# A change to a kernel

A Trainium2 kernel in raw Bass. Each change is traced through the code before it is run; then its result is given, and at the end why.

## The inputs

From the reference program:

~~~python
kernel_name = 'mk_decoder_preln_d1_seqx_r4_2af991'
~~~

The reference program's inputs, by name, type and shape:

~~~text
x: float32 [4, 512, 512]
ctx_2048: float32 [4, 64, 512]
L0_attn_Wq: float32 [2048, 512]
L0_attn_Wk: float32 [2048, 512]
L0_attn_Wv: float32 [2048, 512]
L0_attn_Wa: float32 [16, 512]
L0_attn_Wb: float32 [16, 512]
L0_attn_Wg: float32 [2048, 512]
L0_attn_Wo: float32 [512, 2048]
L0_attn_cw_q: float32 [2048, 4]
L0_attn_cb_q: float32 [2048]
L0_attn_cw_k: float32 [2048, 4]
L0_attn_cb_k: float32 [2048]
L0_attn_cw_v: float32 [2048, 4]
L0_attn_cb_v: float32 [2048]
L0_attn_A_log: float32 [16]
L0_attn_dt_bias: float32 [16]
L0_attn_norm_w: float32 [2048]
L0_xattn_Wq: float32 [512, 512]
L0_xattn_bq: float32 [512]
L0_xattn_Wkv: float32 [512, 1024]
L0_xattn_bkv: float32 [1024]
L0_xattn_Wp: float32 [512, 512]
L0_xattn_bp: float32 [512]
L0_ffn_ln1_w: float32 [512]
L0_ffn_ln2_w: float32 [512]
L0_ffn_wq: float32 [512, 2048]
L0_ffn_wk: float32 [512, 512]
L0_ffn_wv: float32 [512, 512]
L0_ffn_wo: float32 [2048, 512]
L0_ffn_qnorm_w: float32 [2048]
L0_ffn_knorm_w: float32 [512]
L0_ffn_router_w: float32 [512, 8]
L0_ffn_router_bias: float32 [8]
L0_ffn_wg: float32 [8, 512, 256]
L0_ffn_wu: float32 [8, 512, 256]
L0_ffn_wd: float32 [8, 256, 512]
~~~

## The kernel

This version passes the check below. Parts that the changes do not touch are left out, as marked.

~~~python
from contextlib import ExitStack
import concourse.bass as bass
from concourse import mybir
ALU = mybir.AluOpType
ACT = mybir.ActivationFunctionType
AX = mybir.AxisListType
F32 = mybir.dt.float32
F32R = mybir.dt.float32r
BF16 = mybir.dt.bfloat16
P = 128
B, SEQ, DIM = 4, 512, 512
TOK = B * SEQ
TILES = TOK // P
KT = DIM // P
CH = SEQ // P
# ... lines 16 to 30 left out
def bc(col, n):
    return col.unsqueeze(2).to_broadcast([col.shape[0], col.shape[1], n])
# ... lines 33 to 37 left out
    def sem(name):
        held.append(nc.alloc_semaphore(f"{prefix}_{name}"))
        return held[-1]
# ... lines 41 to 47 left out
def front(nc, x_dram, ctx_dram, X, A, const_dram, parts, ptab, wo, wraw, kf, vi, vs, rows_dram):
    with ExitStack() as ctx:
        sem = semaphores(nc, ctx, "fr")
        def sb(n, s, d=F32):
            return ctx.enter_context(nc.sbuf_tensor(f"fr_{n}", s, d))
        G2 = 2 * HEADS
        cst = sb("cst", [P, 3 * P])
        ident = cst[:, C_ID:C_ID + P]
        ones = sb("ones", [P, P])
        xnT = sb("xnT", [P, KT, TOK])
        xt = sb("xt", [P, 2, CH, DIM])
# ... lines 59 to 71 left out
        gsh = [P, B, CH, HEADS]
        z, az, rz, ez, lz = (sb(n, gsh) for n in ("z", "az", "rz", "ez", "lz"))
        beta = sb("beta", gsh)
        sums = sb("sums", [P, HEADS, TILES])
        rows = sb("rows", [P, 2, P])
# ... lines 77 to 85 left out
        Z = [ctx.enter_context(nc.psum_tensor(f"fr_Z{k}", [P, DIM], F32)) for k in range(8)]
        psT = Z[0:2]
# ... lines 88 to 96 left out
        cx_in, wk_in, wv_in, bias_in, w_in = (sem(x) for x in ("cx_in", "wk_in", "wv_in", "bias_in", "w_in"))
# ... lines 98 to 102 left out
        summed, sums_turned, rows_ready, rows_out = sem("summed"), sem("sums_turned"), sem("rows_ready"), sem("rows_out")
        cx_turned, cxT_ready, k_sum, v_sum, kf_taken, step = (sem(x) for x in ("cxt", "cxT", "ksum", "vsum", "kf", "step"))
# ... lines 105 to 108 left out
            def load_x(b):
                sp.dma_start(xt[:, b % 2], x_dram[b * SEQ:(b + 1) * SEQ, :].rearrange("(t p) d -> p t d", p=P)).then_inc(x_in[b % 2], 16)
# ... lines 111 to 254 left out
            def then(ins):
                n[0] += 1
                ins.then_inc(step, 1)
                dve.wait_ge(step, n[0])
# ... lines 259 to 353 left out
SB = 16
BK = B * (P // SB)
# ... lines 356 to 359 left out
def delta_heads(nc, xn_parts, A, const_dram, ptab, wo, wraw, osq, og_dram, lo_dram, images_dram, rows_dram):
    with ExitStack() as ctx:
        sem = semaphores(nc, ctx, "gd")
        def sb(n, s, d=F32):
            return ctx.enter_context(nc.sbuf_tensor(f"gd_{n}", s, d))
        cst = sb("cst", [P, 3 * P])
        ident, later, levels = cst[:, 0:P], cst[:, P:2 * P], cst[:, 2 * P:3 * P]
# ... lines 367 to 389 left out
        diag, row_sums, gap, D = (wo[:, 3, s * BN:(s + 1) * BN].rearrange("p (b t) -> p b t", b=B) for s in range(4))
# ... lines 391 to 397 left out
        R = sb("R", [P, B, P])
# ... lines 399 to 406 left out
        blank = sb("blank", [BK, SB, SB])
# ... lines 408 to 417 left out
        cst_in, w_in, image_in, wo_in = sem("cst_in"), sem("w_in"), sem("image_in"), sem("wo_in")
# ... lines 419 to 433 left out
        y_sum, y_ready, wup, w_ready, tup, t_next = (sem(x) for x in ("ysum", "y", "wup", "w", "tup", "t"))
# ... lines 435 to 442 left out
        STEPS = SB - 1
        def slots(eng, slot):
            slot(-1, 1, False, False, False, True, True)
            slot(-1, 2, False, False, True, True, True)
            slot(-1, 3, False, True, True, True, True)
            with eng.Fori(0, LAST) as i:
                for c in range(CH):
                    slot(i, c, True, True, True, True, True)
            for c in range(CH):
                slot(LAST, c, True, c < CH - 1, c < CH - 2, c < CH - 3, False)
# ... lines 453 to 476 left out
            def store(i, c):
                sp.wait_ge(og_ready, i * CH + c + 2)
                dst = og_dram[bass.ds(i * P, P), :].rearrange("p (b c t) -> p c b t", b=B, c=CH)[:, c]
                sp.dma_start(dst, og[:, c % 2, :].rearrange("p (b t) -> p b t", b=B)).then_inc(og_out[c % 2], 16)
# ... lines 481 to 1037 left out
def delta_out(nc, A, X, x_dram, const_dram, osq, wo, kf, vi, vs, wp, kbd, vq, bqb, bpb, xres, rstd, mean, og_dram):
    with ExitStack() as ctx:
        sem = semaphores(nc, ctx, "go")
        def sb(n, s, d=F32):
            return ctx.enter_context(nc.sbuf_tensor(f"go_{n}", s, d))
        ident = sb("ident", [P, P])
# ... lines 1044 to 1048 left out
        rs = sb("rs", [P, B, CH])
# ... lines 1050 to 1055 left out
        psY = [ctx.enter_context(nc.psum_tensor(f"go_psY{k}", [P, DIM], F32)) for k in range(2)]
        cst_in, eps_set, tile_in, x_in, xw_in = sem("cst_in"), sem("eps_set"), [sem("tile_in0"), sem("tile_in1")], sem("x_in"), sem("xw_in")
        turned, w_lead, copied, root_done, rs_ready = (sem(x) for x in ("turned", "w_lead", "copied", "root", "rs"))
        lead, rest, y_sum, y_ready = (sem(x) for x in ("lead", "rest", "y_sum", "y_ready"))
# ... lines 1060 to 1066 left out
        def tiles(eng, slot):
            for s in range(2):
                slot(s, 0, s, True)
            with eng.Fori(1, TILES // 2 - 1) as i:
                for s in range(2):
                    slot(i * 2 + s, i, s, True)
            slot(TILES - 2, TILES // 2 - 1, 0, True)
            slot(TILES - 1, TILES // 2 - 1, 1, False)
# ... lines 1075 to 1080 left out
        def _(sp):
            def load(t, s):
                sp.dma_start(ogt[:, s], og_tiles[:, :, bass.ds(t * P, P)]).then_inc(tile_in[s], 16)
# ... lines 1084 to 1099 left out
        def _(pool):
# ... lines 1101 to 1105 left out
            for j in range(GH):
                rows = slice(j * XD, (j + 1) * XD)
                nc.gpsimd.tensor_copy(kbd[rows, 0, :, j * KEYS:(j + 1) * KEYS], kT[rows, :, :]).then_inc(part_ready, 1)
            pool.wait_ge(part_ready, GH)
            for j in range(GH):
                rows = slice(j * XD, (j + 1) * XD)
# ... lines 1112 to 1229 left out
def stage_attn(nc, I, const_dram, wo, kf, vi, vs, osq, og_dram, lo_dram, images_dram, rows_dram):
    A = {k[len("L0_attn_"):]: v for k, v in I.items() if k.startswith("L0_attn_")}
    X = {k[len("L0_xattn_"):]: v for k, v in I.items() if k.startswith("L0_xattn_")}
    with ExitStack() as ctx:
        parts = [ctx.enter_context(nc.sbuf_tensor(f"xn_{n}", [P, KT, TOK], F32R)) for n in ("lead", "rest")]
        ptab = ctx.enter_context(nc.sbuf_tensor("ptab", [P, HEADS, PW], F32))
        wraw = wo[:, 0, :].rearrange("p (j n) -> p j n", j=4)
# ... lines 1237 to 1244 stand in the diff
GH = XH // GR
QMAX, PMAX, SMIN = 127.0, 255.0, 1e-8
LN_PMAX = 5.541263545158426
def cross_tiles(nc, X, const_dram, xres, rstd, mean, wp, kbd, vq, bqb, bpb, ahead, xs_dram, out_dram):
    with ExitStack() as ctx:
        sem = semaphores(nc, ctx, "xt")
        def sb(n, s, d=F32):
            return ctx.enter_context(nc.sbuf_tensor(f"xt_{n}", s, d))
        ident = sb("ident", [P, P])
        identb = sb("identb", [P, P], BF16)
        wq = sb("wq", [P, KT, DIM])
        xt = sb("xt", [P, 2, DIM])
# ... lines 1257 to 1270 left out
        sums = sb("sums", [P, 2, XH])
        rec = sb("rec", [P, XH])
# ... lines 1273 to 1279 stand in the diff
        psT = ctx.enter_context(nc.psum_tensor("xt_T", [P, DIM], F32))
        psQ = ctx.enter_context(nc.psum_tensor("xt_Q", [P, DIM], F32))
        psTb = psT[:, :].bitcast(BF16)
        ahead_in = sem("ahead_in")
        blank_set, blank_out = sem("blank_set"), sem("blank_out")
        wq_in = sem("wq_in")
        ident_in, ident_ready, out_done = sem("ident_in"), sem("identb"), [sem("out0"), sem("out1")]
# ... lines 1287 to 1290 left out
        rec_ready, o_ready, o_turned, oT_ready, y_sum, bias_ready, y_ready, st_ready = (
# ... lines 1292 to 1294 left out
        def tiles(eng, slot):
            last = TILES - 1
            slot(0, 0, 0, last)
            with eng.Fori(0, (TILES - 4) // 2) as i:
                slot(i * 2 + 1, i, 1, 3)
                slot(i * 2 + 2, i + 1, 0, 3)
            for t in range(TILES - 3, TILES):
                slot(t, t // 2, t % 2, last - t)
        def first(t):
            return isinstance(t, int) and t == 0
        @block.sync
        def _(sp):
            sp.dma_start(ident[:, :], const_dram[:, C_ID:C_ID + P]).then_inc(ident_in, 16)
            sp.dma_start(wq[:, :, :], X["Wq"].rearrange("(k p) n -> p k n", p=P)).then_inc(wq_in, 16)
            for dst, src in ahead:
# ... lines 1310 to 1321 stand in the diff
                sp.wait_ge(out_done[s], 16 + 8 * TILES)
        @block.gpsimd
        def _(pool):
            def fetch(t, par):
                nc.gpsimd.tensor_tensor(xt[:, par, :], xres[:, bass.ds(t, 1), :].rearrange("p o d -> p (o d)"), bpb[:, :], ALU.add).then_inc(bias_ready, 1)
            def slot(t, i, s, left):
                if left > 0:
# ... lines 1329 to 1334 stand in the diff
        @block.tensor
        def _(pe):
# ... lines 1337 to 1592 left out
EXPERTS, INNER = 8, 256
# ... lines 1594 to 1599 left out
def self_project(nc, F, x_dram, const_dram, rope_dram, weights, xn_dram, qk_dram, v_dram, qk_last):
    with ExitStack() as ctx:
        sem = semaphores(nc, ctx, "sp")
        def sb(n, s, d=F32):
            return ctx.enter_context(nc.sbuf_tensor(f"sp_{n}", s, d))
# ... lines 1605 to 1607 left out
        ident = sb("ident", [P, P])
# ... lines 1609 to 1612 left out
        xt = sb("xt", [P, 2, DIM])
        xn = sb("xn", [P, 2, DIM])
        hn = sb("hn", [P, DIM])
        hT = sb("hT", [P, KT, P])
# ... lines 1617 to 1639 left out
        q_sum, k_sum, v_sum, sq_done, ss_done, root_q, root_k, rq_ready, rk_ready = (
            sem(x) for x in ("qsum", "ksum", "vsum", "sq", "ss", "rootq", "rootk", "rq", "rk"))
# ... lines 1642 to 1647 left out
        def tiles(eng, slot):
            for c in range(CH):
                slot(c, 0, c, c == 0, CH)
            with eng.Fori(1, B - 1) as b:
                for c in range(CH):
                    slot(b * CH + c, b, c, False, CH)
            for c in range(CH):
                slot(TILES - CH + c, B - 1, c, False, CH - 1 - c)
# ... lines 1656 to 1659 left out
            def load(b, c):
                sp.dma_start(xt[:, c % 2, :], rows(x_dram, b, c)).then_inc(x_in[c % 2], 16)
# ... lines 1662 to 1695 left out
        def _(pe):
# ... lines 1697 to 1721 left out
            def second(t):
# ... lines 1723 to 1932 left out
class Route:
    def __init__(self, nc, ctx):
        def sb(n, s, d=F32):
            return ctx.enter_context(nc.sbuf_tensor(f"ro_{n}", s, d))
# ... lines 1937 to 1945 stand in the diff
        self.ms, self.rs, self.eps, self.half = sb("ms", [P, CH]), sb("rs", [P, CH]), sb("eps", [P, CH]), sb("half", [P, CH])
# ... lines 1947 to 1952 stand in the diff
        self.pick = sb("pick", [P, 2, TILES, EXPERTS])
# ... lines 1954 to 1959 stand in the diff
    then(nc.vector.tensor_scalar(R.ex[:], R.ex[:], 1.0, None, ALU.add))
    then(nc.vector.reciprocal(R.sig[:, R.tiles(r), :], R.ex[:]))
    then(nc.vector.tensor_tensor(R.key[:], R.sig[:, R.tiles(r), :], R.per_expert(R.rb[:, :]), ALU.add))
def pick_expert(nc, then, R, r, turn):
# ... lines 1964 to 1974 stand in the diff
        to = R.off[:, i + 1, :] if i + 1 < CH else R.count[:, :]
        then(nc.vector.tensor_tensor(to, R.off[:, i, :], totals[:, i, :], ALU.add))
    then(nc.vector.tensor_tensor(R.place[:, R.tiles(r), :], R.off[:], within, ALU.add))
def expert_rows(nc, then, R, r):
    then(nc.vector.tensor_tensor(R.key[:], R.place[:, R.tiles(r), :], R.per_expert(R.first_row[:, :]), ALU.add))
# ... lines 1980 to 1986 stand in the diff
            return ctx.enter_context(nc.sbuf_tensor(f"sa_{n}", s, d))
        ident, xt = R.ident, R.x1
# ... lines 1989 to 1997 left out
        sums = sb("sums", [P, 2, CH])
# ... lines 1999 to 2005 left out
        def part(buffer, h, rest):
# ... lines 2007 to 2015 left out
        y_sum, x1_ready = sem("ysum"), sem("x1")
        route_in, set_up, sq_done, eps_added, rs_ready, h2_ready, h_turned, hT_ready, logits, ex_done = (
# ... lines 2018 to 2023 stand in the diff
            return bass.ds(b * SEQ, SEQ)
        @block.sync
        def _(sp):
            def load_queries(b, g, lo=0, hi=QG, done=None):
                hs = slice(g * QG + lo, g * QG + hi)
                sp.dma_start(qT[:, hs, :], qk_dram[bass.ds(b, 1), hs].rearrange("o h p t -> p (o h) t")).then_inc(done or q_in[g], 16)
            def load_keys(b, lo=0, hi=KV, done=k_in):
                sp.dma_start(kT[:, lo:hi, :], qk_dram[bass.ds(b, 1), HEADS + lo:HEADS + hi].rearrange("o h p t -> p (o h) t")).then_inc(done, 16)
            def load_values(b):
# ... lines 2033 to 2056 stand in the diff
            sp.dma_start(neg[:, :], const_dram[:, C_NEG:C_NEG + P]).then_inc(cst_in, 16)
            load_keys(0, 1, KV)
# ... lines 2059 to 2075 left out
        def _(pe):
            def scores(b, h):
# ... lines 2078 to 2081 left out
                for r, (bank, tiles) in enumerate(S_BANKS):
                    pe.wait_ge(exp_done, n * 3 + r + 1)
                    for i, col in tiles:
                        w = (i + 1) * P
                        rows = slice(i * P, (i + 1) * P)
# ... lines 2087 to 2131 left out
            for b in range(B):
# ... lines 2133 to 2147 left out
                for h in range(HEADS):
# ... lines 2149 to 2160 left out
                    if b >= 1:
# ... lines 2162 to 2169 left out
                            turn_rows(b - 1, 2)
                            turn_rows(b - 1, 3)
# ... lines 2172 to 2178 stand in the diff
            def exps(n, par):
                for r, (bank, tiles) in enumerate(S_BANKS):
# ... lines 2181 to 2201 left out
            def lead_o(b, h):
# ... lines 2203 to 2206 left out
                nc.scalar.copy(part(o_parts, h, 0), qT[:, h, :]).then_inc(leads, 1)
            def square(r, i):
                if i == 0 and r == 0:
                    act.wait_ge(qk_last, 16)
# ... lines 2211 to 2220 stand in the diff
                if b == 0:
                    act.wait_ge(k_first, 16)
# ... lines 2223 to 2256 left out
        def _(pool):
# ... lines 2258 to 2263 left out
            for h in range(HEADS):
# ... lines 2265 to 2271 left out
                nc.gpsimd.tensor_tensor(wo_parts[1][:, h, :], raw, wo_parts[0][:, h, :].bitcast(F32), ALU.subtract).then_inc(wo_ready, 1)
            pool.wait_ge(set_up, 2 * EXPERTS + 3)
            for r in range(B - 1):
                pool.wait_ge(sq_done, (r + 1) * CH)
# ... lines 2276 to 2281 stand in the diff
                        n = r * CH + i
                        nc.gpsimd.indirect_dma_start(xs_dram, bass.IndirectOffsetOnAxis(R.row_i[:, j, n:n + 1], 0), R.h2[:, i, :], None).then_inc(R.sent, 16)
        @block.vector
        def _(dve):
# ... lines 2286 to 2326 left out
            def then(ins):
                done[0] += 1
                ins.then_inc(step, 1)
                dve.wait_ge(step, done[0])
# ... lines 2331 to 2336 left out
            def batch(b, more):
# ... lines 2338 to 2348 left out
                for h in range(2, HEADS):
                    rest_o(b, h)
                    if b >= 1:
# ... lines 2352 to 2377 stand in the diff
                    split(b + 1)
                dve.wait_ge(x_in, b * 16 + 16)
                for i in range(CH):
                    dve.wait_ge(y_sum, b * CH + i + 1)
                    nc.vector.tensor_tensor(xt[:, i, :], Bk[Y_BANKS[i]][:, :], xt[:, i, :], ALU.add).then_inc(x1_ready, 1)
            split(0)
# ... lines 2384 to 2409 stand in the diff
        owner = sb("owner", [P, MT])
# ... lines 2411 to 2444 stand in the diff
        def _(sp):
            for e in range(EXPERTS):
# ... lines 2447 to 2484 stand in the diff
            pool.wait_ge(order_set, 1)
            nc.gpsimd.tensor_copy(order[:, :], order_i[:, :]).then_inc(order_set, 1)
            pool.wait_ge(sq_done, CH)
# ... lines 2488 to 2510 stand in the diff
                nc.scalar.activation(squares[:, i, :], R.x1[:, i, :], ACT.Square, scale=DIM ** -0.5, accum_out=R.ms[:, i:i + 1]).then_inc(sq_done, 1)
            act.wait_ge(R.sent, 16 * 2 * CH * last)
# ... lines 2513 to 2526 stand in the diff
                    act.wait_ge(a_ready, j)
                nc.scalar.activation(sg[:, :], psG[j % 2][:, 0:INNER], ACT.Silu).then_inc(silu_done, 1)
# ... lines 2529 to 2532 left out
        def _(pe):
# ... lines 2534 to 2542 left out
            mm.then_inc(logits, 1)
            pe.wait_ge(chosen, 1)
# ... lines 2545 to 2555 stand in the diff
                if j >= 2:
                    pe.wait_ge(y_ready, j - 1)
# ... lines 2558 to 2591 left out
        def _(dve):
            n = [0]
            def then(ins):
# ... lines 2595 to 2602 stand in the diff
                then(nc.vector.tensor_scalar(count[:, :], count[:, :], MAGIC, MAGIC, ALU.add, ALU.subtract))
                then(nc.vector.tensor_copy(used[:, 0, :], count[:, :]))
                for l, d in enumerate((1, 2, 4)):
# ... lines 2606 to 2609 left out
                then(nc.vector.tensor_tensor(after[:], used[:, 1].unsqueeze(1).to_broadcast(msh), bc(order[:, :], EXPERTS), ALU.is_le))
                then(nc.vector.tensor_reduce(owner[:, :], after[:], AX.X, ALU.add))
# ... lines 2612 to 2638 stand in the diff
                                        R.ln2[:, :].unsqueeze(2).to_broadcast([P, KT, P]), ALU.mult).then_inc(h_weighed, 1)
            dve.wait_ge(ex_done, 1)
            score_keys(nc, then, R, last)
            pick_expert(nc, then, R, last, 0)
# ... lines 2643 to 2655 stand in the diff
                    dve.wait_ge(gu_sum, j - 1)
                nc.vector.tensor_tensor(hT[:, j % 2], psT[j % 2][:, :].rearrange("p (k n) -> p k n", k=KT),
                                        R.ln2[:, :].unsqueeze(2).to_broadcast([P, KT, P]), ALU.mult).then_inc(hT_ready, 1)
# ... lines 2659 to 2662 left out
            for j in range(MT):
                if j + 1 < MT:
                    copy_rows(j + 1)
                dve.wait_ge(silu_done, j + 1)
# ... lines 2667 to 2683 stand in the diff
def stage_self(nc, I, x_dram, const_dram, rope_dram, weights, xn_dram, qk_dram, v_dram, qk_last):
    F = {k[len("L0_ffn_"):]: v for k, v in I.items() if k.startswith("L0_ffn_")}
    self_project(nc, F, x_dram, const_dram, rope_dram, weights, xn_dram, qk_dram, v_dram, qk_last)
def build(nc, I, out):
# ... lines 2688 to 2696 stand in the diff
    A = {k[len("L0_attn_"):]: v for k, v in I.items() if k.startswith("L0_attn_")}
    X = {k[len("L0_xattn_"):]: v for k, v in I.items() if k.startswith("L0_xattn_")}
    outer = ExitStack()
    qk_last = semaphores(nc, outer, "qk")("last")
    with ExitStack() as ctx:
        held = ctx.enter_context(ExitStack())
        def kept(n, s, d=F32):
            return held.enter_context(nc.sbuf_tensor(f"x_{n}", s, d, side="right"))
# ... lines 2705 to 2717 left out
        cross_tiles(nc, X, I["const"], xres, rstd, mean, wp, kbd, vq, bqb, bpb, ahead, xs_dram, xb_dram)
        held.close()
        stage_self(nc, I, xb_dram, I["const"], I["rope"], weights, xn_dram, qk_dram, v_dram, qk_last)
# ... lines 2721 to 2728 stand in the diff
    r = np.arange(P)
# ... lines 2730 to 2748 left out
def kernel(**inputs):
# ... lines 2750 to 2753 left out
    arrays, I = {}, {}
    def give(name, a):
        arrays[f"in_{name}"] = a
        I[name] = nc.dram_tensor(f"in_{name}", a.shape, mybir.dt.from_np(a.dtype), kind="ExternalInput").ap()
# ... lines 2758 to 2766 left out
    got = run(nc, [arrays], core_ids=[0]).results[0]["out"]
    return got.reshape(B, SEQ, DIM)
~~~

## The check

Each version is built for the chip and then run in the instruction-level simulator with its race detector on. The run must end, and the outputs must be finite and agree with the reference within bounds. A version can fail by a data race, a semaphore race, a deadlock, NaN or inf, wrong values, a read of memory that it has not written, or a refusal by the build. The simulator fills memory that was never written with NaN and refuses most reads of bytes that still belong to an earlier tile. The race detector takes semaphore waits and drains, with what follows from them, as order. Queue order serves between TensorE's matmuls and transposes, except in the row-tile case below; on another engine it does not order a compute instruction's write after an earlier compute instruction's read, whatever the distance. It also counts as data races, when nothing orders them, two engines on one PSUM bank and 32-partition quadrant, reads included; two matmuls from different row tiles of one tiling mode into one bank and quadrant; and two Pool instructions in which different Q7 cores both read or both write the same 16 partitions, the cores being counted from each operand's start partition. A wait on an engine's compute instruction covers its earlier compute instructions. Most reads of SBUF or PSUM bytes last written under another tensor's name are refused, padding included.

## Change 1, to the kernel above

~~~diff
--- before.py
+++ after.py
@@ -1237,8 +1237,10 @@
         front(nc, I["x"], I["ctx_2048"], X, A, const_dram, parts, ptab, wo, wraw, kf, vi, vs, rows_dram)
         delta_heads(nc, parts, A, const_dram, ptab, wo, wraw, osq, og_dram, lo_dram, images_dram, rows_dram)
 XH, XD = 16, 32
-XS_ROWS = 8 * TOK
-XS_STEP = XS_ROWS // TILES
+XS_STEP = 8 * TOK // TILES
+XS_ROWS = 8 * TOK + P
+ROW = DIM + 16
+AT_ID, AT_FIRST, AT_SHARE = DIM, DIM + 1, DIM + 2
 KEYS = 256
 KTL = KEYS // P
 GR = DIM // P
@@ -1273,7 +1275,7 @@
         o = sb("o", [P, XH, XD])
         oT = sb("oT", [P, GR, P])
         y = sb("y", [P, 2, DIM])
-        blank = sb("blank", [P, DIM])
+        blank = sb("blank", [P, ROW])
         psS = [ctx.enter_context(nc.psum_tensor(f"xt_S{k}", [P, GH, KEYS], F32)) for k in range(2)]
         psP = ctx.enter_context(nc.psum_tensor("xt_P", [P, GH * KTL, P], BF16))
         psO = ctx.enter_context(nc.psum_tensor("xt_O", [P, XH, XD], F32))
@@ -1310,12 +1312,13 @@
                 sp.dma_start(dst, src).then_inc(ahead_in, 16)
             def slot(t, i, s, left):
                 sp.dma_start(xs_dram[bass.ds(t * XS_STEP, XS_STEP), :].rearrange("(j p) d -> p j d", p=P),
-                             blank[:, :].unsqueeze(1).to_broadcast([P, XS_STEP // P, DIM])).then_inc(blank_out, 16)
+                             blank[:, :].unsqueeze(1).to_broadcast([P, XS_STEP // P, ROW])).then_inc(blank_out, 16)
                 sp.wait_ge(y_ready, t + 2)
                 sp.dma_start(out_dram[bass.ds(t * P, P), :], y[:, s, :]).then_inc(out_done[s], 16)
-            sp.wait_ge(blank_set, 1)
+            sp.wait_ge(blank_set, 2)
+            sp.dma_start(xs_dram[XS_ROWS - P:XS_ROWS, :], blank[:, :]).then_inc(blank_out, 16)
             tiles(sp, slot)
-            sp.wait_ge(blank_out, 16 * TILES)
+            sp.wait_ge(blank_out, 16 * TILES + 16)
             if ahead:
                 sp.wait_ge(ahead_in, 16 * len(ahead))
             for s in range(2):
@@ -1329,6 +1332,8 @@
                     pool.wait_ge(y_ready, t + 1)
                     fetch(t + 1, 1 - s)
             nc.gpsimd.memset(blank[:, :], 0.0).then_inc(blank_set, 1)
+            pool.wait_ge(blank_set, 1)
+            nc.gpsimd.iota(blank[:, AT_ID:AT_ID + 1].bitcast(mybir.dt.int32), [[1, 1]], base=TOK, channel_multiplier=1).then_inc(blank_set, 1)
             pool.wait_ge(ident_in, 16)
             fetch(0, 0)
             tiles(pool, slot)
@@ -1937,9 +1942,9 @@
         I32 = mybir.dt.int32
         self.ident, self.upper, self.ones = sb("ident", [P, P]), sb("upper", [P, P]), sb("ones", [P, P])
         self.x1 = sb("x1", [P, CH, DIM])
-        self.h2 = sb("h2", [P, CH, DIM])
+        self.h2 = sb("h2", [P, CH, ROW])
         sem = semaphores(nc, ctx, "ro")
-        self.x1_out, self.sent = sem("x1_out"), sem("sent")
+        self.base_out, self.sent = sem("base_out"), sem("sent")
         self.hT = sb("hT", [P, 2, KT, P])
         self.ln2, self.rw, self.rb = sb("ln2", [P, KT]), sb("rw", [P, KT, EXPERTS]), sb("rb", [P, EXPERTS])
         self.rank, self.first_row = sb("rank", [P, EXPERTS]), sb("first_row", [P, EXPERTS])
@@ -1947,6 +1952,7 @@
         self.shape = [P, CH, EXPERTS]
         self.ex, self.key, self.eq, self.two, self.off = (sb(n, self.shape) for n in ("ex", "key", "eq", "two", "off"))
         self.top = sb("top", [P, CH])
+        self.total = sb("total", [P, CH])
         self.row = sb("row", [P, 2, CH])
         self.row_i = sb("row_i", [P, 2, TILES], I32)
         self.sig, self.place = sb("sig", [P, TILES, EXPERTS]), sb("place", [P, TILES, EXPERTS])
@@ -1954,6 +1960,8 @@
         self.count = sb("count", [P, EXPERTS])
     def tiles(self, r):
         return slice(r * CH, (r + 1) * CH)
+    def extra(self, at):
+        return self.h2[:, :, at:at + 1].rearrange("p t o -> p (t o)")
     def per_expert(self, v):
         return v.unsqueeze(1).to_broadcast(self.shape)
 def score_keys(nc, then, R, r):
@@ -1964,11 +1972,20 @@
     then(nc.vector.tensor_reduce(R.top[:, :], R.key[:], AX.X, ALU.max))
     then(nc.vector.tensor_tensor(R.eq[:], R.key[:], bc(R.top[:, :], EXPERTS), ALU.is_equal))
     then(nc.vector.tensor_tensor(R.eq[:], R.eq[:], R.per_expert(R.rank[:, :]), ALU.mult))
-    then(nc.vector.tensor_reduce(R.top[:, :], R.eq[:], AX.X, ALU.max))
-    then(nc.vector.tensor_tensor(R.pick[:, turn, R.tiles(r), :], R.eq[:], bc(R.top[:, :], EXPERTS), ALU.is_equal))
+    best = R.extra(AT_FIRST) if turn == 0 else R.top[:, :]
+    then(nc.vector.tensor_reduce(best, R.eq[:], AX.X, ALU.max))
+    then(nc.vector.tensor_tensor(R.pick[:, turn, R.tiles(r), :], R.eq[:], bc(best, EXPERTS), ALU.is_equal))
 def drop_expert(nc, then, R, r):
     then(nc.vector.tensor_scalar(R.eq[:], R.pick[:, 0, R.tiles(r), :], -1e30, None, ALU.mult))
     then(nc.vector.tensor_tensor(R.key[:], R.key[:], R.eq[:], ALU.add))
+def shares(nc, then, R, r):
+    for turn in range(2):
+        then(nc.vector.tensor_tensor(R.eq[:], R.pick[:, turn, R.tiles(r), :], R.sig[:, R.tiles(r), :], ALU.mult))
+        then(nc.vector.tensor_reduce(R.row[:, turn, :], R.eq[:], AX.X, ALU.add))
+    then(nc.vector.tensor_tensor(R.total[:, :], R.row[:, 0, :], R.row[:, 1, :], ALU.add))
+    then(nc.vector.reciprocal(R.total[:, :], R.total[:, :]))
+    for turn in range(2):
+        then(nc.vector.tensor_tensor(R.extra(AT_SHARE + turn), R.row[:, turn, :], R.total[:, :], ALU.mult))
 def places(nc, then, R, r, totals, within):
     then(nc.vector.tensor_copy(R.off[:, 0, :], R.count[:, :]))
     for i in range(CH):
@@ -1980,7 +1997,7 @@
     for turn in range(2):
         then(nc.vector.tensor_tensor(R.eq[:], R.pick[:, turn, R.tiles(r), :], R.key[:], ALU.mult))
         then(nc.vector.tensor_reduce(R.row[:, turn, :], R.eq[:], AX.X, ALU.add))
-def self_attention(nc, F, R, const_dram, xn_dram, qk_dram, v_dram, x1_dram, xs_dram, qk_last):
+def self_attention(nc, F, R, const_dram, xn_dram, qk_dram, v_dram, xb_dram, acc_dram, xs_dram, qk_last):
     with ExitStack() as ctx:
         sem = semaphores(nc, ctx, "sa")
         def sb(n, s, d=F32):
@@ -2018,6 +2035,7 @@
             sem(x) for x in ("route_in", "set_up", "sq", "eps_added", "rs", "h2", "h_turned", "hT", "logits", "ex"))
         step, chosen, ranked, routed = (sem(x) for x in ("step", "chosen", "ranked", "routed"))
         k_first, q_first = sem("k_first"), sem("q_first")
+        xb_in, base_added, marked = [sem("xb_in0"), sem("xb_in1")], sem("base_added"), sem("marked")
         block = ctx.enter_context(nc.Block())
         Y_BANKS = (3, 4, 5, 6)
         def cols(b):
@@ -2033,24 +2051,32 @@
                 sp.dma_start(v[:, :, :], v_dram[cols(b), :].rearrange("(t p) d -> p t d", p=P)).then_inc(v_in, 16)
             def load_residual(b):
                 sp.dma_start(xt[:, :, :], xn_dram[cols(b), :].rearrange("(t p) d -> p t d", p=P)).then_inc(x_in, 16)
+            def load_base(r, i):
+                sp.dma_start(R.hT[:, i % 2].rearrange("p k n -> p (k n)"), xb_dram[bass.ds(r * SEQ + i * P, P), :]).then_inc(xb_in[i % 2], 16)
             def batch(b, more):
+                if b >= 1:
+                    r = b - 1
+                    if r == 0:
+                        sp.wait_ge(qk_last, 16)
+                    else:
+                        sp.wait_ge(logits, r)
+                    load_base(r, 0)
+                    load_base(r, 1)
+                    for i in range(CH):
+                        sp.wait_ge(base_added, r * CH + i + 1)
+                        sp.dma_start(acc_dram[bass.ds(r * SEQ + i * P, P), :], xt[:, i, :]).then_inc(R.base_out, 16)
+                        if i + 2 < CH:
+                            load_base(r, i + 2)
+                    sp.wait_ge(R.base_out, (r + 1) * CH * 16)
+                    load_residual(b)
                 if more:
                     sp.wait_ge(s_sum, (b + 1) * HEADS * 3)
-                    if b + 1 == B - 1:
-                        sp.wait_ge(qk_last, 16)
                     load_keys(b + 1)
                     for g in range(HEADS // QG):
                         sp.wait_ge(rests, b * HEADS + (g + 1) * QG)
                         if g == 0:
                             load_values(b + 1)
                         load_queries(b + 1, g)
-                for i in range(CH):
-                    sp.wait_ge(x1_ready, b * CH + i + 1 + CH)
-                    sp.dma_start(x1_dram[bass.ds(b * SEQ + i * P, P), :], xt[:, i, :]).then_inc(R.x1_out, 16)
-                if more:
-                    sp.wait_ge(R.x1_out, (b + 1) * CH * 16)
-                    sp.wait_ge(h2_ready, (b + 1) * CH)
-                    load_residual(b + 1)
             load_keys(0, 0, 1, k_first)
             load_queries(0, 0, 0, 2, q_first)
             sp.dma_start(ident[:, :], const_dram[:, C_ID:C_ID + P]).then_inc(cst_in, 16)
@@ -2172,7 +2198,7 @@
                         elif h == 5:
                             route(b - 1, 2)
                             route(b - 1, 3)
-                        elif h == 11:
+                        elif h == 9:
                             ranks(b - 1)
         @block.scalar
         def _(act):
@@ -2211,10 +2237,10 @@
                 elif i == 0:
                     act.wait_ge(R.sent, 16 * 2 * CH * r)
                 act.wait_ge(x1_ready, r * CH + i + 1 + CH)
-                nc.scalar.activation(R.h2[:, i, :], xt[:, i, :], ACT.Square, scale=DIM ** -0.5, accum_out=R.ms[:, i:i + 1]).then_inc(sq_done, 1)
+                nc.scalar.activation(R.h2[:, i, 0:DIM], xt[:, i, :], ACT.Square, scale=DIM ** -0.5, accum_out=R.ms[:, i:i + 1]).then_inc(sq_done, 1)
             def scale_rows(r, i):
                 act.wait_ge(rs_ready, r + 1)
-                nc.scalar.activation(R.h2[:, i, :], xt[:, i, :], ACT.Copy, scale=R.rs[:, i:i + 1]).then_inc(h2_ready, 1)
+                nc.scalar.activation(R.h2[:, i, 0:DIM], xt[:, i, :], ACT.Copy, scale=R.rs[:, i:i + 1]).then_inc(h2_ready, 1)
             act.sem_inc(exp_done, 3)
             act.sem_inc(o_ready, 2)
             for b in range(B):
@@ -2276,6 +2302,17 @@
                 nc.gpsimd.tensor_tensor(R.rs[:, :], R.ms[:, :], R.eps[:, :], ALU.add).then_inc(eps_added, 1)
                 pool.wait_ge(eps_added, r + 1)
                 nc.gpsimd.tensor_tensor(R.rs[:, :], R.rs[:, :], R.half[:, :], ALU.pow).then_inc(rs_ready, 1)
+                if r > 0:
+                    pool.wait_ge(R.sent, 16 * 2 * CH * r)
+                else:
+                    pool.wait_ge(qk_last, 16)
+                    nc.gpsimd.memset(R.h2[:, :, DIM + 4:ROW], 0.0).then_inc(marked, 1)
+                nc.gpsimd.iota(R.h2[:, :, AT_ID:AT_ID + 1].bitcast(mybir.dt.int32), [[P, CH], [1, 1]], base=r * SEQ, channel_multiplier=1).then_inc(marked, 1)
+                pool.wait_ge(h2_ready, (r + 1) * CH)
+                for i in range(CH):
+                    pool.wait_ge(xb_in[i % 2], (r * 2 + i // 2 + 1) * 16)
+                    nc.gpsimd.tensor_tensor(xt[:, i, :], xt[:, i, :], R.hT[:, i % 2].rearrange("p k n -> p (k n)"), ALU.add).then_inc(base_added, 1)
+                pool.wait_ge(marked, r + 2)
                 pool.wait_ge(routed, r + 1)
                 for j in range(2):
                     for i in range(CH):
@@ -2352,26 +2389,28 @@
                         r = b - 1
                         if h == 2:
                             dve.wait_ge(route_in, 16 * 5)
+                            dve.wait_ge(base_added, (r + 1) * CH)
                             weigh_rows(r, 0)
                             weigh_rows(r, 1)
                         elif h == 4:
                             weigh_rows(r, 2)
                             weigh_rows(r, 3)
-                        elif h == 8:
+                        elif h == 7:
                             dve.wait_ge(set_up, 2 * EXPERTS + 3)
                             dve.wait_ge(ex_done, r + 1)
                             score_keys(nc, then, R, r)
+                        elif h == 8:
+                            pick_expert(nc, then, R, r, 0)
+                            drop_expert(nc, then, R, r)
                         elif h == 9:
-                            pick_expert(nc, then, R, r, 0)
-                        elif h == 10:
-                            drop_expert(nc, then, R, r)
-                        elif h == 11:
                             pick_expert(nc, then, R, r, 1)
                             nc.vector.tensor_tensor(R.two[:], R.pick[:, 0, R.tiles(r), :], R.pick[:, 1, R.tiles(r), :], ALU.add).then_inc(chosen, 1)
-                        elif h == 13:
+                        elif h == 10:
+                            shares(nc, then, R, r)
+                        elif h == 11:
                             dve.wait_ge(ranked, r + 1)
                             places(nc, then, R, r, counts(1), counts(2))
-                        elif h == 14:
+                        elif h == 12:
                             expert_rows(nc, then, R, r)
                             nc.vector.tensor_copy(R.row_i[:, :, R.tiles(r)], R.row[:]).then_inc(routed, 1)
                 if more:
@@ -2384,26 +2423,18 @@
             for b in range(B):
                 batch(b, b + 1 < B)
 MT = (2 * TOK - EXPERTS) // P + EXPERTS
-def moe_sparse(nc, F, R, x_dram, x1_dram, xs_dram, y_dram, out_dram):
+SLOTS = 6
+def moe_sparse(nc, F, R, xb_dram, acc_dram, xs_dram, out_dram):
     with ExitStack() as ctx:
         sem = semaphores(nc, ctx, "ms")
         def sb(n, s, d=F32):
             return ctx.enter_context(nc.sbuf_tensor(f"ms_{n}", s, d))
         I32 = mybir.dt.int32
         ident = R.ident
-        x1 = sb("x1", [P, TILES, DIM])
-        xb = sb("xb", [P, 2, DIM])
-        gsh = [P, TILES, EXPERTS]
-        eq = sb("eq", gsh)
-        top = sb("top", [P, TILES])
-        share = sb("share", [P, 2, TILES])
+        xb = sb("xb", [P, CH, DIM])
         count = sb("count", [P, EXPERTS])
         gap = sb("gap", [P, EXPERTS])
         used = sb("used", [P, 2, EXPERTS])
-        base = sb("base", [P, EXPERTS])
-        place = sb("place", gsh)
-        where = sb("where", [P, 2, TILES])
-        slot_i = sb("slot", [P, 2, TILES], I32)
         order_i = sb("order_i", [P, MT], I32)
         order = sb("order", [P, MT])
         after = sb("after", [P, MT, EXPERTS])
@@ -2411,34 +2442,33 @@
         owner_i = sb("owner_i", [P, MT], I32)
         row = sb("row", [P, MT])
         row_i = sb("row_i", [P, MT], I32)
-        got_rows = sb("got_rows", [P, 2, 2, DIM])
+        owner_key = sb("owner_key", [P, MT])
+        part = sb("part", [P, MT, 2])
+        weight = sb("weight", [P, MT])
         wgu = sb("wgu", [P, EXPERTS, KT, 2 * INNER])
         wd = sb("wd", [P, EXPERTS, IT, DIM])
-        xr = sb("xr", [P, 2, DIM])
+        xr = sb("xr", [P, SLOTS, ROW])
         hT = sb("hT", [P, 2, KT, P])
         sg = sb("sg", [P, INNER])
         a = sb("a", [P, 2, INNER])
         aT = sb("aT", [P, 2, IT, P])
         y = sb("y", [P, 2, DIM])
-        got = got_rows[:, :, :, :]
         psT = [ctx.enter_context(nc.psum_tensor(f"ms_T{k}", [P, DIM], F32)) for k in range(2)]
         psG = [ctx.enter_context(nc.psum_tensor(f"ms_G{k}", [P, DIM], F32)) for k in range(2)]
         psY = [ctx.enter_context(nc.psum_tensor(f"ms_Y{k}", [P, DIM], F32)) for k in range(2)]
         psA = ctx.enter_context(nc.psum_tensor("ms_A", [P, IT, P], F32))
         psL = ctx.enter_context(nc.psum_tensor("ms_L", [P, 3, CH, EXPERTS], F32))
-        w_in, x1_in = sem("w_in"), sem("x1_in")
-        xb_in = [sem("xb_in0"), sem("xb_in1")]
+        w_in, xb_in = sem("w_in"), sem("xb_in")
         sq_done, eps_added, rs_ready, h2_ready, h_turned, h_weighed, logits, ex_done, order_set = (
             sem(x) for x in ("sq", "eps_added", "rs", "h2", "h_turned", "h_weighed", "logits", "ex", "order"))
-        step, chosen, ranked, routed, owned, slotted = (sem(x) for x in ("step", "chosen", "ranked", "routed", "owned", "slotted"))
+        step, chosen, ranked, routed, owned, marked = (sem(x) for x in ("step", "chosen", "ranked", "routed", "owned", "marked"))
         xr_in, xr_turned, hT_ready, gu_sum, silu_done, a_ready, a_turned, aT_ready, y_sum, y_ready = (
             sem(x) for x in ("xr_in", "xrturned", "hT", "gusum", "silu", "a", "aturned", "aT", "ysum", "y"))
-        xr_got = [sem("xr_in0"), sem("xr_in1")]
-        y_out = [sem("y_out0"), sem("y_out1")]
-        added, g_in, first_done, second_done, out_done = sem("added"), [sem("g_in0"), sem("g_in1")], sem("first"), sem("second"), sem("out")
+        xr_got = [sem(f"xr_in{k}") for k in range(SLOTS)]
+        weighted, summed, base_added, out_done = sem("weighted"), sem("summed"), sem("base_added"), sem("out")
         block = ctx.enter_context(nc.Block())
         last = B - 1
-        squares = got_rows[:, :, :, :].rearrange("p a b d -> p (a b) d")
+        squares = xr[:, :, 0:DIM]
         turns = psT + psG
         route_hT = [R.hT[:, 0], R.hT[:, 1], hT[:, 0], hT[:, 1]]
         @block.sync
@@ -2447,38 +2477,27 @@
                 for j, name in enumerate(("wg", "wu")):
                     sp.dma_start(wgu[:, e, :, j * INNER:(j + 1) * INNER], F[name][e].rearrange("(k p) n -> p k n", p=P)).then_inc(w_in, 16)
                 sp.dma_start(wd[:, e, :, :], F["wd"][e].rearrange("(k p) n -> p k n", p=P)).then_inc(w_in, 16)
+            for i in range(CH):
+                sp.dma_start(xb[:, i, :], xb_dram[(last * CH + i) * P:(last * CH + i + 1) * P, :]).then_inc(xb_in, 16)
             def load(j):
+                if j >= SLOTS:
+                    sp.wait_ge(summed, 16 * (j - SLOTS + 1))
                 at = sp.value_load(row_i[0:1, j:j + 1], min_val=0, max_val=XS_ROWS - P)
-                sp.dma_start(xr[:, j % 2, :], xs_dram[bass.ds(at, P), :]).then_inc(xr_got[j % 2], 16)
-            def load_x(t):
-                sp.dma_start(xb[:, t % 2, :], x_dram[t * P:(t + 1) * P, :]).then_inc(xb_in[t % 2], 16)
+                sp.dma_start(xr[:, j % SLOTS, :], xs_dram[bass.ds(at, P), :]).then_inc(xr_got[j % SLOTS], 16)
             sp.wait_ge(R.sent, 16 * 2 * TILES)
             sp.wait_ge(owned, 1)
             load(0)
             load(1)
-            sp.wait_ge(R.x1_out, 16 * TILES)
+            for i in range(CH):
+                sp.wait_ge(base_added, i + 1)
+                sp.dma_start(acc_dram[(last * CH + i) * P:(last * CH + i + 1) * P, :], R.x1[:, i, :]).then_inc(R.base_out, 16)
+            for j in range(2, MT):
+                sp.wait_ge(xr_turned, j - 1)
+                load(j)
+            sp.wait_ge(summed, 16 * MT)
             for b in range(B):
-                sp.dma_start(x1[:, b * CH:(b + 1) * CH, :], x1_dram[b * SEQ:(b + 1) * SEQ, :].rearrange("(t p) d -> p t d", p=P)).then_inc(x1_in, 16)
-            load_x(0)
-            load_x(1)
-            def store(j):
-                sp.wait_ge(y_ready, j + 1)
-                sp.dma_start(y_dram[j * P:(j + 1) * P, :], y[:, j % 2, :]).then_inc(y_out[j % 2], 16)
-            for j in range(MT):
-                if j + 2 < MT:
-                    sp.wait_ge(xr_turned, j + 1)
-                    load(j + 2)
-                if j + 2 < TILES:
-                    sp.wait_ge(added, j + 1)
-                    load_x(j + 2)
-                if j >= 2:
-                    store(j - 2)
-            for j in (MT - 2, MT - 1):
-                store(j)
-            for t in range(TILES):
-                sp.wait_ge(second_done, t + 1)
-                sp.dma_start(out_dram[t * P:(t + 1) * P, :], x1[:, t, :]).then_inc(out_done, 16)
-            sp.wait_ge(out_done, 16 * TILES)
+                sp.dma_start(out_dram[b * SEQ:(b + 1) * SEQ, :], acc_dram[b * SEQ:(b + 1) * SEQ, :]).then_inc(out_done, 16)
+            sp.wait_ge(out_done, 16 * B)
         @block.gpsimd
         def _(pool):
             nc.gpsimd.iota(order_i[:, :], [[1, MT]], base=0, channel_multiplier=0).then_inc(order_set, 1)
@@ -2488,23 +2507,24 @@
             nc.gpsimd.tensor_tensor(R.rs[:, :], R.ms[:, :], R.eps[:, :], ALU.add).then_inc(eps_added, 1)
             pool.wait_ge(eps_added, 1)
             nc.gpsimd.tensor_tensor(R.rs[:, :], R.rs[:, :], R.half[:, :], ALU.pow).then_inc(rs_ready, 1)
+            pool.wait_ge(R.sent, 16 * 2 * CH * last)
+            nc.gpsimd.iota(R.h2[:, :, AT_ID:AT_ID + 1].bitcast(I32), [[P, CH], [1, 1]], base=last * SEQ, channel_multiplier=1).then_inc(marked, 1)
+            pool.wait_ge(marked, 1)
             pool.wait_ge(routed, 1)
             for j in range(2):
                 for i in range(CH):
                     n = last * CH + i
                     nc.gpsimd.indirect_dma_start(xs_dram, bass.IndirectOffsetOnAxis(R.row_i[:, j, n:n + 1], 0), R.h2[:, i, :], None).then_inc(R.sent, 16)
-            pool.wait_ge(x1_in, 16 * B)
-            for t in range(TILES):
-                pool.wait_ge(xb_in[t % 2], t // 2 * 16 + 16)
-                nc.gpsimd.tensor_tensor(x1[:, t, :], x1[:, t, :], xb[:, t % 2, :], ALU.add).then_inc(added, 1)
-            pool.wait_ge(slotted, 1)
-            for s in range(2):
-                pool.wait_ge(y_out[s], (MT + 1 - s) // 2 * 16)
-            for t in range(TILES):
-                if t >= 2:
-                    pool.wait_ge(second_done, t - 1)
-                for j in range(2):
-                    nc.gpsimd.indirect_dma_start(got[:, t % 2, j, :], None, y_dram, bass.IndirectOffsetOnAxis(slot_i[:, j, t:t + 1], 0)).then_inc(g_in[t % 2], 16)
+            pool.wait_ge(xb_in, 16 * CH)
+            for i in range(CH):
+                nc.gpsimd.tensor_tensor(R.x1[:, i, :], R.x1[:, i, :], xb[:, i, :], ALU.add).then_inc(base_added, 1)
+            pool.wait_ge(R.base_out, 16 * TILES)
+            for j in range(MT):
+                if j > 0:
+                    pool.wait_ge(summed, 16 * j)
+                pool.wait_ge(y_ready, j + 1)
+                rows = xr[:, j % SLOTS, AT_ID:AT_ID + 1].bitcast(I32)
+                nc.gpsimd.indirect_dma_start(acc_dram, bass.IndirectOffsetOnAxis(rows, 0), y[:, j % 2, :], None, compute_op=ALU.add).then_inc(summed, 16)
         @block.scalar
         def _(act):
             for i in range(CH):
@@ -2513,14 +2533,15 @@
             act.wait_ge(rs_ready, 1)
             act.wait_ge(sq_done, CH)
             for i in range(CH):
-                nc.scalar.activation(R.h2[:, i, :], R.x1[:, i, :], ACT.Copy, scale=R.rs[:, i:i + 1]).then_inc(h2_ready, 1)
+                nc.scalar.activation(R.h2[:, i, 0:DIM], R.x1[:, i, :], ACT.Copy, scale=R.rs[:, i:i + 1]).then_inc(h2_ready, 1)
             act.wait_ge(logits, 1)
             nc.scalar.activation(R.ex[:], psL[:, 0], ACT.Exp, scale=-1.0).then_inc(ex_done, 1)
             def move_out(j):
                 act.wait_ge(y_sum, j + 1)
+                act.wait_ge(weighted, j + 1)
                 if j >= 2:
-                    act.wait_ge(y_out[j % 2], j // 2 * 16)
-                nc.scalar.copy(y[:, j % 2, :], psY[j % 2][:, :]).then_inc(y_ready, 1)
+                    act.wait_ge(summed, 16 * (j - 1))
+                nc.scalar.activation(y[:, j % 2, :], psY[j % 2][:, :], ACT.Copy, scale=weight[:, j:j + 1]).then_inc(y_ready, 1)
             for j in range(MT):
                 act.wait_ge(gu_sum, j + 1)
                 if j > 0:
@@ -2545,11 +2566,11 @@
             pe.matmul(psL[:, 1], R.ones[:, :], R.two[:], start=True, stop=True)
             pe.matmul(psL[:, 2], R.upper[:, :], R.two[:], start=True, stop=True).then_inc(ranked, 1)
             def turn_rows(j):
-                pe.wait_ge(xr_got[j % 2], j // 2 * 16 + 16)
+                pe.wait_ge(xr_got[j % SLOTS], j // SLOTS * 16 + 16)
                 if j >= 2:
                     pe.wait_ge(hT_ready, j - 1)
                 for k in range(KT):
-                    tr = pe.transpose(psT[j % 2][:, k * P:(k + 1) * P], xr[:, j % 2, k * P:(k + 1) * P], ident[:, :])
+                    tr = pe.transpose(psT[j % 2][:, k * P:(k + 1) * P], xr[:, j % SLOTS, k * P:(k + 1) * P], ident[:, :])
                 tr.then_inc(xr_turned, 1)
             def down(j, e):
                 pe.wait_ge(aT_ready, j + 1)
@@ -2595,8 +2616,6 @@
                 n[0] += 1
                 ins.then_inc(step, 1)
                 dve.wait_ge(step, n[0])
-            def per_expert(v):
-                return v.unsqueeze(1).to_broadcast(gsh)
             def owners():
                 msh = [P, MT, EXPERTS]
                 then(nc.vector.tensor_scalar(count[:, :], R.count[:, :], 1.0 / P, 63.5 / P, ALU.mult, ALU.add))
@@ -2612,27 +2631,18 @@
                 then(nc.vector.tensor_scalar(owner[:, :], owner[:, :], float(EXPERTS - 1), None, ALU.min))
                 then(nc.vector.tensor_copy(owner_i[:, :], owner[:, :]))
                 then(nc.vector.tensor_scalar(gap[:, :], count[:, :], -float(P), float(TOK), ALU.mult, ALU.add))
-                skipped = after[:, :, 0:EXPERTS - 1]
-                then(nc.vector.tensor_tensor(skipped, skipped, gap[:, 0:EXPERTS - 1].unsqueeze(1).to_broadcast([P, MT, EXPERTS - 1]), ALU.mult))
-                then(nc.vector.tensor_reduce(row[:, :], skipped, AX.X, ALU.add))
+                then(nc.vector.tensor_tensor(after[:], after[:], gap[:, :].unsqueeze(1).to_broadcast(msh), ALU.mult))
+                then(nc.vector.tensor_reduce(row[:, :], after[:], AX.X, ALU.add))
                 then(nc.vector.scalar_tensor_tensor(out=row[:, :], in0=order[:, :], scalar=float(P), in1=row[:, :], op0=ALU.mult, op1=ALU.add))
                 then(nc.vector.tensor_scalar(row[:, :], row[:, :], float(XS_ROWS - P), None, ALU.min))
                 nc.vector.tensor_copy(row_i[:, :], row[:, :]).then_inc(owned, 1)
-            def slots():
-                then(nc.vector.tensor_tensor(base[:, :], used[:, 1], count[:, :], ALU.subtract))
-                then(nc.vector.tensor_scalar(base[:, :], base[:, :], float(P), -1.0, ALU.mult, ALU.add))
-                then(nc.vector.tensor_tensor(place[:], R.place[:], per_expert(base[:, :]), ALU.add))
-                for turn in range(2):
-                    then(nc.vector.tensor_tensor(eq[:], R.pick[:, turn], place[:], ALU.mult))
-                    then(nc.vector.tensor_reduce(where[:, turn], eq[:], AX.X, ALU.add))
-                nc.vector.tensor_copy(slot_i[:], where[:]).then_inc(slotted, 1)
-            def shares():
-                for turn in range(2):
-                    then(nc.vector.tensor_tensor(eq[:], R.pick[:, turn], R.sig[:], ALU.mult))
-                    then(nc.vector.tensor_reduce(share[:, turn], eq[:], AX.X, ALU.add))
-                then(nc.vector.tensor_tensor(top[:, :], share[:, 0], share[:, 1], ALU.add))
-                then(nc.vector.reciprocal(top[:, :], top[:, :]))
-                then(nc.vector.tensor_tensor(share[:], share[:], top[:, :].unsqueeze(1).to_broadcast([P, 2, TILES]), ALU.mult))
+                then(nc.vector.tensor_scalar(owner_key[:, :], owner[:, :], -1.0, float(EXPERTS), ALU.mult, ALU.add))
+            def weigh(j):
+                at = xr[:, j % SLOTS]
+                for turn, same in enumerate((ALU.is_equal, ALU.not_equal)):
+                    then(nc.vector.scalar_tensor_tensor(out=part[:, j, turn:turn + 1], in0=at[:, AT_FIRST:AT_FIRST + 1], scalar=owner_key[:, j:j + 1],
+                                                        in1=at[:, AT_SHARE + turn:AT_SHARE + turn + 1], op0=same, op1=ALU.mult))
+                nc.vector.tensor_tensor(weight[:, j:j + 1], part[:, j, 0:1], part[:, j, 1:2], ALU.add).then_inc(weighted, 1)
             for i in range(CH):
                 dve.wait_ge(h_turned, i + 1)
                 nc.vector.tensor_tensor(route_hT[i], turns[i][:, :].rearrange("p (k n) -> p k n", k=KT),
@@ -2643,13 +2653,12 @@
             drop_expert(nc, then, R, last)
             pick_expert(nc, then, R, last, 1)
             nc.vector.tensor_tensor(R.two[:], R.pick[:, 0, R.tiles(last), :], R.pick[:, 1, R.tiles(last), :], ALU.add).then_inc(chosen, 1)
+            shares(nc, then, R, last)
             dve.wait_ge(ranked, 1)
             places(nc, then, R, last, psL[:, 1], psL[:, 2])
             expert_rows(nc, then, R, last)
             nc.vector.tensor_copy(R.row_i[:, :, R.tiles(last)], R.row[:]).then_inc(routed, 1)
             owners()
-            slots()
-            shares()
             def copy_rows(j):
                 dve.wait_ge(xr_turned, j + 1)
                 if j >= 2:
@@ -2667,17 +2676,10 @@
                 if j >= 2:
                     dve.wait_ge(a_turned, j - 1)
                 nc.vector.tensor_tensor(a[:, j % 2, :], psG[j % 2][:, INNER:2 * INNER], sg[:, :], ALU.mult).then_inc(a_ready, 1)
+                weigh(j)
                 if j >= 1:
                     copy_products(j - 1)
             copy_products(MT - 1)
-            for t in range(TILES):
-                dve.wait_ge(added, t + 1)
-                dve.wait_ge(g_in[t % 2], t // 2 * 32 + 32)
-                nc.vector.scalar_tensor_tensor(out=x1[:, t, :], in0=got[:, t % 2, 0, :], scalar=share[:, 0, t:t + 1], in1=x1[:, t, :],
-                                               op0=ALU.mult, op1=ALU.add).then_inc(first_done, 1)
-                dve.wait_ge(first_done, t + 1)
-                nc.vector.scalar_tensor_tensor(out=x1[:, t, :], in0=got[:, t % 2, 1, :], scalar=share[:, 1, t:t + 1], in1=x1[:, t, :],
-                                               op0=ALU.mult, op1=ALU.add).then_inc(second_done, 1)
 def projections(nc, ctx):
     return [ctx.enter_context(nc.sbuf_tensor(f"f_{n}", [P, KT, w], F32)) for n, w in
             (("wq", HEADS * DH), ("wk", KV * DH), ("wv", KV * DH))]
@@ -2688,9 +2690,9 @@
     og_dram = nc.dram_tensor("gated_outputs", (HEADS * P, TOK), F32, kind="Internal").ap()
     qk_dram = nc.dram_tensor("turned_queries_keys", (B, HEADS + KV, DH, SEQ), F32, kind="Internal").ap()
     v_dram, xn_dram = (nc.dram_tensor(n, (TOK, DIM), F32, kind="Internal").ap() for n in ("values", "normalised"))
-    xs_dram = nc.dram_tensor("expert_rows", (XS_ROWS, DIM), F32, kind="Internal").ap()
-    y_dram = nc.dram_tensor("expert_outputs", (MT * P, DIM), F32, kind="Internal").ap()
-    xb_dram, x1_dram = (nc.dram_tensor(n, (TOK, DIM), F32, kind="Internal").ap() for n in ("after_cross", "x1"))
+    xs_dram = nc.dram_tensor("expert_rows", (XS_ROWS, ROW), F32, kind="Internal").ap()
+    acc_dram = nc.dram_tensor("sums", (TOK + P, DIM), F32, kind="Internal").ap()
+    xb_dram = nc.dram_tensor("after_cross", (TOK, DIM), F32, kind="Internal").ap()
     rows_dram = nc.dram_tensor("decay_sums", (HEADS, CH, B, P), F32, kind="Internal").ap()
     lo_dram = nc.dram_tensor("triangles", (2, B, P + 1, P), F32, kind="Internal").ap()
     images_dram = [nc.dram_tensor(n, (2, B, P + 1, P), F32, kind="Internal").ap() for n in ("inverse_image", "turned_image")]
@@ -2721,8 +2723,8 @@
     F = {k[len("L0_ffn_"):]: v for k, v in I.items() if k.startswith("L0_ffn_")}
     with ExitStack() as ctx:
         R = Route(nc, ctx)
-        self_attention(nc, F, R, I["const"], xn_dram, qk_dram, v_dram, x1_dram, xs_dram, qk_last)
-        moe_sparse(nc, F, R, xb_dram, x1_dram, xs_dram, y_dram, out)
+        self_attention(nc, F, R, I["const"], xn_dram, qk_dram, v_dram, xb_dram, acc_dram, xs_dram, qk_last)
+        moe_sparse(nc, F, R, xb_dram, acc_dram, xs_dram, out)
     outer.close()
 def shape_constants():
     import numpy as np
~~~

### Trace

1. Hunks in order.
   - XS_ROWS becomes 8·2048+128 = 16512. ROW is 528, with id, first and share columns at 512 to 515.
   - Cross stage: `blank` widens, an iota fills its id column, and one extra DMA fills the last P rows of `xs_dram`.
   - Route: `h2` widens, `total` is added, and `base_out` replaces `x1_out`.
   - Routing helpers: `pick_expert` stores the first rank and `shares` is new.
   - Self attention: `xb_dram` rows go through `R.hT`, Pool adds them to `xt`, and SP stores to `acc_dram`. Head numbers move.
   - `moe_sparse`: `y_dram`, the gathers and `slots()` go. Six `xr` slots, `weigh`, a scaled `move_out` and an accumulating scatter into `acc_dram` come in.
   - `build`: `acc_dram` is (TOK + P, DIM).

2. Blank rows. Pool memsets, waits `blank_set` 1, then iota raises it to 2, and SP waits 2. Row t·1024+j·128+p receives id 2048+p. The extra DMA fills rows 16384 to 16511. `blank_out` totals 16·16+16 = 272, which is the wait. Every byte of `xs_dram` is written.

3. Are ids unique within one scatter? Experts occupy 2048-row regions and tiles start at multiples of 128, so a blank row at partition p carries 2048+p. Real ids are below 2048 and appear once per expert. The Trainium skill's DMA page requires unique destination indices in one DMA, and each tile meets this.

4. Tile start rows. `after` now covers all eight experts. For order j beyond the used total U, row = 8·2048 − 128U + 128j ≥ 16384, clamped to XS_ROWS − P = 16384. Idle tiles therefore read the extra blank block, in bounds. MT = 4088//128+8 = 39.

5. `h2` columns. The id comes from iota, first from `pick_expert`, the shares from `shares`, and 516 to 527 from the memset at r = 0. `marked` stands at 2 for r = 0 and 4 for r = 2, matching `r + 2`. Can DVE overwrite columns that older scatters still read? Pool waits `R.sent` 128r before its adds, and DVE waits `base_added` (r+1)·4 before picking, so no. In the MoE stage ACT waits `R.sent` 384 before `h2_ready`, which precedes the logits and the pick.

6. `R.hT` as staging. SP waits `qk_last` at r = 0, otherwise `logits` r. Slot 0 takes i = 0 and 2, with Pool waits of 16 and 32 at r = 0, and 80 and 96 at r = 2, which fits two loads per slot and round. `load_base(r, i + 2)` follows `base_added` for i, so one load per slot is in flight. DVE's `weigh_rows` writes hT only after all four adds.

7. `xt`. Pool adds after `h2_ready` (r+1)·4, hence after ACT's reads. Stores follow each `base_added`, and `load_residual(b)` follows `base_out` 64(r+1). The removed `h2_ready` wait is covered through Pool. The removed later `qk_last` wait is covered by the one at b = 1.

8. Could the head moves deadlock? DVE at h = 2 now needs all four scaled rows, and h = 7 needs `ex_done`. ACT's placement of `scale_rows` and of the route Exp is left out, so no cycle can be shown. PE's `ranks` and DVE's `chosen` both move from 11 to 9, keeping their relation. `shares` writes `R.row` before `expert_rows`, in waited DVE steps.

9. `xr` slots. Load 6 waits `summed` 16, and load 38 waits 16·33 = 528, tile 32's scatter. That scatter follows `y_ready`, `weighted` and PE's turn, so every reader of the slot is finished. PE waits `xr_got` j//6·16+16: 16 for j = 0, 64 for j = 20 (slot 2), and 112 for j = 38 (slot 2). `weigh(j)` follows `xr_turned` through `copy_rows`, so the row has landed. ACT's squares in slots 0 to 3 precede `R.sent` 512.

10. `move_out`. At j = 2 it waits `summed` 16, freeing y slot 0; at j = 38 it waits 592. Pool waits `summed` 16j before scatter j, so two accumulates never overlap. This meets the DMA page's warning about reads and later writes in an accumulate. `owner_key` = 8 − owner must match `rank`, whose values are left out. Blank rows have first 0 and both shares 0, giving weight 0.

11. Base rows. Twelve stores in self attention and four in MoE make `base_out` 256, and Pool waits 16·16. These stores cover rows 0 to 2047. SP copies out after `summed` 624. The order is closed.

12. Who writes `acc_dram[2048:2176]`? `build` creates it as Internal. Self attention stores at `r * SEQ + i * P` for r = 0 to 2, reaching row 1535. MoE stores 1536 to 2047. No printed DMA initialises the last 128 rows, and no other printed call receives `acc_dram`.

13. Are those rows touched? Padding rows of partly filled expert tiles, and all of an idle tile, carry 2048+p. `compute_op=ALU.add` reads the destination and then writes it, as the Trainium skill's DMA page says. The first padding row therefore reads a never-written row, NaN in the simulator. The addend is 0.0, so NaN stays NaN. The output DMA copies only rows 0 to 2047, so output values are untouched; the fault is the read itself.

14. Growth in SBUF outside MoE is small: 64 bytes in `blank`, 256 in `h2`, 16 in `total`. MoE removes a 32 KiB `x1`. The index is an int32 view in SBUF, and its maximum 2175 fits 2176 rows.

15. Weighing: synchronisation closes everywhere the printed lines reach. The one open fault is the accumulating scatter's read of the unwritten tail of `acc_dram`, met at the first tile with padding and on every schedule. Refusal as an unwritten read is the likelier form, ahead of NaN on the way. A pass remains possible if a destination read in an accumulate is not checked, since the outputs never include those rows.

Verdict before the run: it reads memory that it has not written, or goes out of bounds (chance of passing: 42 in 100).

### Result

The version passed the check. It also gave the right result on a Trainium2 chip.

## Why change 1 passed

A near version read memory that it had not written, or went out of bounds:

~~~text
RuntimeError: Attempt to read data for sbuf tensor ro_h2 (id: 168) accessed memory that's potentially conflicting with
  - f_wq (line 2681, 
~~~

From that version to this one:

~~~diff
--- before.py
+++ after.py
@@ -2305,4 +2305,7 @@
                 if r > 0:
                     pool.wait_ge(R.sent, 16 * 2 * CH * r)
+                else:
+                    pool.wait_ge(qk_last, 16)
+                    nc.gpsimd.memset(R.h2[:, :, DIM + 4:ROW], 0.0).then_inc(marked, 1)
                 nc.gpsimd.iota(R.h2[:, :, AT_ID:AT_ID + 1].bitcast(mybir.dt.int32), [[P, CH], [1, 1]], base=r * SEQ, channel_multiplier=1).then_inc(marked, 1)
                 pool.wait_ge(h2_ready, (r + 1) * CH)
@@ -2310,5 +2313,5 @@
                     pool.wait_ge(xb_in[i % 2], (r * 2 + i // 2 + 1) * 16)
                     nc.gpsimd.tensor_tensor(xt[:, i, :], xt[:, i, :], R.hT[:, i % 2].rearrange("p k n -> p (k n)"), ALU.add).then_inc(base_added, 1)
-                pool.wait_ge(marked, r + 1)
+                pool.wait_ge(marked, r + 2)
                 pool.wait_ge(routed, r + 1)
                 for j in range(2):
~~~

The scatter sends whole rows: `R.h2[:, i, :]` is now `ROW` = 528 columns wide, while ACT writes only `R.h2[:, i, 0:DIM]`. Pool's iota fills column 512, and DVE fills 513 (`AT_FIRST`) and 514 to 515 (`AT_SHARE`). Nothing computes columns 516 to 527, yet every `indirect_dma_start` from `R.h2` reads them.

`nc.gpsimd.memset(R.h2[:, :, DIM + 4:ROW], 0.0)` gives them an owner. Later rounds and `moe_sparse` never overwrite those columns, so one memset at r = 0 serves all 16 row tiles. `marked` then reads 2, 3, 4 for r = 0, 1, 2, and `pool.wait_ge(marked, r + 2)` holds the scatters behind both the memset and the round's iota.

The near version lacks the memset. Its message names a read of `ro_h2` conflicting with `f_wq`, the old projection weights. The message does not name the instruction; the first scatter's read of the padding is the likely one. The deciding rule comes from the check: most reads of SBUF or PSUM bytes last written under another tensor's name are refused, padding included. The added `qk_last` wait stands before the memset. ACT's own wait on `qk_last`, then `sq_done`, likely orders Pool there already; a version without only that wait was not run.

The unwritten tail of `acc_dram` did not stop the run. `out_dram` is copied from rows 0 to 2047 only.

The trace in hindsight. The forecast was wrong. Step 13 went wrong: "the fault is the read itself". It carried the refusal rule to the destination that `compute_op=ALU.add` reads in DRAM, without showing that the checker tests this read. Step 15 repeated it as "The one open fault" and called refusal "the likelier form", though it conceded that doubt.

The facts of steps 12 and 13 stand: no printed line initialises rows 2048 to 2175 of `acc_dram`, and padding rows are aimed there by `base=TOK`. The passing version has this access. The printed lines show that it is harmless to the result: real ids stay below 2048, and the final copies take `b * SEQ:(b + 1) * SEQ` for four batches, ending at row 2047. Whether the simulator ignores such a read or treats it in another way, the run does not show.

Step 5 did give "516 to 527 from the memset at r = 0" and counted `marked` correctly. It did not say that these columns would otherwise hold another tensor's bytes and that the full-row scatter reads them, which is where the near version differs. The other counts hold on recounting.

To carry over. When a row is widened to carry metadata and then sent whole by DMA, account for every column of the new width, padding included, and check that the sender waits for its writer. For float32 DRAM rows that serve only as the dump for an accumulating scatter's zero-weight padding, like the tail of `acc_dram` here, check whether anything else reads them or copies them out before calling their contents a failure.
